# A change to a kernel

A Trainium2 kernel in raw Bass. Each change is traced through the code before it is run; then its result is given, and at the end why.

## The kernel

This version passes the check below. Parts that the changes do not touch are left out, as marked.

~~~python
from contextlib import ExitStack
import numpy as np
import concourse.bass as bass
from concourse import mybir
F32 = mybir.dt.float32
F32R = mybir.dt.float32r
BF16 = mybir.dt.bfloat16
I32 = mybir.dt.int32
ALU = mybir.AluOpType
ACT = mybir.ActivationFunctionType
AX = mybir.AxisListType
P = 128
B, L, D = 8, 256, 256
LK = 1601
H, HD = 16, 128
KVC, QC, R = 64, 96, 64
LOOKBACK = 8
NE, O = 8, 256
# ... lines 19 to 21 left out
DC = D // P
TPB = L // P
TILES = B * TPB
HG = 4
GPT = H // HG
GROUPS = TILES * GPT
SLOTS = TPB * GPT
# ... lines 29 to 35 stand in the diff
NOWHERE = 8192.0
RANKS = D + 2 * NE
def kernel_program(nc, x, ctx_t, itok, w_kvc, w_dq, w_uq_t, w_qr, w_uk_t, w_kr, w_uv_t, w_o,
                   gate_w, gate_b, expert_w, expert_b, rope, w_kvc_t, out):
    with ExitStack() as ctx:
        def sb(name, shape, dt=F32):
            return ctx.enter_context(nc.sbuf_tensor(name, shape, dt))
        def sem(name):
            return ctx.enter_context(nc.semaphore(name))
        slots = nc.dram_tensor("slots", (NE * CAP, ROW), F32)
        halves = nc.dram_tensor("halves", (2 * NS * P, D), F32)
        psum = ctx.enter_context(nc.psum_tensor("psum", [P, 8 * 512], F32))
        bank = [psum[:, 512 * i:512 * i + 512] for i in range(8)]
        x_all = sb("x_all", [P, TILES, D])
# ... lines 50 to 52 left out
        we_hi, we_lo = sb("we_hi", [P, DC, NE * O], F32R), sb("we_lo", [P, DC, NE * O], F32R)
# ... lines 54 to 61 stand in the diff
        wcat = sb("wcat", [P, DC, P])
# ... lines 63 to 78 left out
        def S(name):
            if name not in block_sems:
                block_sems[name] = sem(name)
            return block_sems[name]
# ... lines 83 to 91 left out
        xT_hi = [sb(f"xT_hi{i}", [P, DC, P], F32R) for i in range(2)]
        xT_lo = [sb(f"xT_lo{i}", [P, DC, P], F32R) for i in range(2)]
# ... lines 94 to 101 stand in the diff
        ctxT = tmp("ctxT", [P, DC, B, P])
        wkvcT = tmp("wkvcT", [KVC, D])
        wuqT = tmp("wuqT", [P, H, QC])
        wukT = tmp("wukT", [P, H, KVC])
        wqr = tmp("wqr", [QC, H, R])
# ... lines 107 to 113 stand in the diff
        table_probe = tmp("table_probe", [P, 1])
# ... lines 115 to 121 stand in the diff
        veps_all = tmp("veps_all", [P, TILES])
# ... lines 123 to 129 stand in the diff
        X_PARTS = [slice(0, TPB), slice(TPB, 6), slice(6, 11), slice(11, TILES)]
        def norm_stats(dve, ts):
            for t in range(ts.start, ts.stop):
                dve.bn_stats(st_all[:, t, :], x_all[:, t, :]).then_inc(S("st_done"), 1)
# ... lines 134 to 141 left out
        def _(sp):
            def load_x(i):
                ts = X_PARTS[i]
# ... lines 145 to 186 left out
        def _(pool):
            pool.memset(half_neg[:], -0.5).then_inc(S("half_set"), 1)
            pool.memset(ident[:], 0.0).then_inc(S("ident_zero"), 1)
            pool.iota(kidx_i[:], [[1, P]], base=0, channel_multiplier=0).then_inc(S("iota_done"), 1)
            pool.wait_ge(S("ident_zero"), 1)
# ... lines 192 to 198 stand in the diff
            pool.dma_start(wg[:], gate_w.rearrange("(c p) n -> p c n", p=P)).then_inc(S("ld_eb_wg"), 16)
            pool.wait_ge(S("half_set"), 1)
            pool.wait_ge(S("veps_done"), 1)
            pool.tensor_tensor(rstd_all[:, 0:TPB], veps_all[:, 0:TPB], half_neg[:, 0:TPB], ALU.pow).then_inc(S("rstd_done"), 1)
            pool.dma_start(eb[:], expert_b.rearrange("e (a n) -> (e a) n", n=P)).then_inc(S("ld_eb_wg"), 16)
            pool.wait_ge(S("veps_done"), 2)
            ts = X_PARTS[1]
# ... lines 206 to 223 left out
        def _(dve):
# ... lines 225 to 263 left out
            dve.tensor_scalar(flag[:], bank[5][0:1, 0:1], float(P), None, ALU.is_ge).then_inc(S("flag_done"), 1)
            dve.wait_ge(S("ld_x1"), 16)
            norm_stats(dve, X_PARTS[1])
# ... lines 267 to 281 stand in the diff
                dve.wait_ge(S("wq_hi_done"), i + 1)
                dve.tensor_tensor(wq_lo[:, 8 * i:8 * i + 8, 0:KVC],
                                  bank[4 + i][0:QC, :].rearrange("p (h n) -> p h n", h=8),
                                  wq_hi[:, 8 * i:8 * i + 8, 0:KVC].bitcast(F32), ALU.subtract).then_inc(S("wq_lo_done"), 1)
# ... lines 286 to 326 left out
        def gb(name, shape, dt=F32):
            return general_mem.enter_context(nc.sbuf_tensor(name, shape, dt))
# ... lines 329 to 339 left out
        o_l = gb("o_l", [P, H * KVC])
# ... lines 341 to 346 stand in the diff
        qT = [sb(f"qT{i}", [P, HG, P]) for i in range(2)]
# ... lines 348 to 353 left out
        oT_hi = [sb(f"oT_hi{i}", [P, 2, P], F32R) for i in range(2)]
# ... lines 355 to 366 stand in the diff
        passed, weighed = sb("passed", [P, NJ, NE - 1]), sb("weighed", [P, NJ, NE - 1])
# ... lines 368 to 374 stand in the diff
        general_names = [
# ... lines 376 to 380 left out
        names = ["q_done", "qT_done", "s_done", "pT_done", "pv_done", "y_done", "xT_done", "gate_done", "e_done",
                 "nope_copied", "qT_sb", "exp_done", "pT_sb", "oT_hi_done", "xT_hi_done", "relu_done",
                 "rope_parts", "score_max", "recip_done", "oT_lo_done", "x2_done",
# ... lines 384 to 396 stand in the diff
            if not isinstance(n, int) or n > 0:
                eng.wait_ge(m[name], n)
# ... lines 399 to 462 left out
        def we_high(act, n):
            c, cols = expert_piece(n)
# ... lines 465 to 467 left out
        def we_low(pool, n):
            c, cols = expert_piece(n)
# ... lines 470 to 472 left out
        FOLDS, EXPERT_PIECES = PAIRS // 2, DC * NE // 2
# ... lines 474 to 484 stand in the diff
            return isinstance(i, int) and i >= FIRST_JOB_SLOT
        def x2_of(tile):
            return x_all[:, bass.ds(tile, 1), :].rearrange("p a d -> p (a d)")
# ... lines 488 to 495 left out
        def mm3(pe, out_ap, l_hi, l_lo, r_hi, r_lo, start=True, stop=True):
            pe.matmul(out_ap, l_hi, r_hi, start=start, stop=False)
            pe.matmul(out_ap, l_hi, r_lo, start=False, stop=False)
            return pe.matmul(out_ap, l_lo, r_hi, start=False, stop=stop)
# ... lines 500 to 508 left out
        def tiles(eng, batch_steps, tile_steps):
            with eng.Fori(0, B) as b:
                batch_steps(b)
                for j in range(TPB):
                    tile_steps(b, j, TPB * b + j)
# ... lines 514 to 520 stand in the diff
            sp.dma_start(rope_l[:], rope.rearrange("(c p) (a n) -> p c a n", p=P, a=2)).then_inc(m["g_rope_ld"], 16)
# ... lines 522 to 535 left out
        def general_pe(pe):
            for n in range(FOLDS):
                fold_o(pe, n)
            for n in range(1, B):
                x_turn(pe, n)
# ... lines 541 to 547 stand in the diff
                    for c in range(DC):
                        mm = pe.matmul(bank[n][0:KVC, 0:w], wkvc[:, c, :], ctx_l[:, c, at:at + w], start=(c == 0), stop=(c == DC - 1))
                mm.then_inc(m["g_kvT_mm"], 1)
                pe.wait_ge(m["g_kvT_sb"], 4 * (b + 1))
                for k, _ in CHUNKS:
                    at = KVC * (k % 8)
# ... lines 554 to 563 left out
            def tile(b, j, t):
# ... lines 565 to 602 left out
                for c in range(DC):
                    mm = gate_product(pe, c, 0, B_X)
# ... lines 605 to 611 stand in the diff
# ... lines 612 to 614 left out
        def general_act(act):
# ... lines 616 to 628 left out
            def tile(b, j, t):
# ... lines 630 to 646 left out
                for e in range(NE):
                    act.wait_ge(m["g_acc"], NE * t + e)
                    act.activation(eout[0][:, 0, :], bank[e // 2][:, O * (e % 2):O * (e % 2) + O], ACT.Relu,
                                   scale=gates[0][:, e:e + 1]).then_inc(m["g_relu"], 1)
            tiles(act, batch, tile)
        def general_pool(pool):
            for i in (2, 3):
# ... lines 654 to 660 stand in the diff
            pool.iota(le_l[:].bitcast(I32), [[1, LP]], base=0, channel_multiplier=0).then_inc(m["g_const"], 1)
# ... lines 662 to 665 left out
        def general_dve(dve, carry_wait, top_two):
# ... lines 667 to 671 left out
            for n in range(1, B):
# ... lines 673 to 679 stand in the diff
# ... lines 680 to 704 left out
            def tile(b, j, t):
# ... lines 706 to 767 left out
                for e in range(NE):
# ... lines 769 to 773 left out
                    dve.tensor_tensor(acc[0][:], x2_g[:] if e == 0 else acc[0][:], eout[0][:, 0, :], ALU.add
                                      ).then_inc(m["g_acc"], 1)
# ... lines 776 to 810 stand in the diff
                if g == 1 and live(t - 2, TILES):
# ... lines 812 to 851 left out
                if g == 0 and live(t - 2, TILES):
# ... lines 853 to 857 left out
# ... lines 858 to 863 stand in the diff
# ... lines 864 to 886 left out
                if live(i - 2, GROUPS):
# ... lines 888 to 895 left out
# ... lines 896 to 921 stand in the diff
        def _(act):
            def exps(i, r, half):
                for h in range(2 * half, 2 * half + 2):
# ... lines 925 to 941 stand in the diff
                if isinstance(i, int) and i == 0:
# ... lines 943 to 951 left out
                if live(i - 2, GROUPS):
                    at_least(act, "pT_done", i - 1)
                    at_least(act, "pv_done", i - 3)
                    act.copy(pT[r][:], B_PT[:, :].rearrange("p (h n) -> p h n", h=HG)).then_inc(m["pT_sb"], 1)
                if g == 0 and live(t - 2, TILES):
# ... lines 957 to 962 stand in the diff
                    at_least(act, "qT_done", i)
                    act.copy(q_sb[1 - r][:, :, 0:KVC],
                             B_Q[:, :].rearrange("p (h n) -> p h n", h=HG)[:, :, 0:KVC]).then_inc(m["nope_copied"], 1)
# ... lines 966 to 977 left out
                if live(i - 2, GROUPS):
# ... lines 979 to 1004 stand in the diff
        def _(pool):
            def slot(b, k):
# ... lines 1007 to 1021 left out
                        pool.tensor_tensor(rstd2[:], veps2[:], half_neg[:, 0:1], ALU.pow).then_inc(m["rstd2_done"], 1)
# ... lines 1023 to 1030 left out
                    pool.tensor_tensor(rstd2[:], veps2[:], half_neg[:, 0:1], ALU.pow).then_inc(m["rstd2_done"], 1)
# ... lines 1032 to 1051 left out
                if g == 2 and live(tq, TILES):
                    at_least(pool, "mask_step", 4 * tq + 1)
                    pool.sem_inc(m["waits_passed"], 1)
                    pool.tensor_scalar(m_before[:], kidx[:], seg_t[:, 1:2], NEG, ALU.is_lt, ALU.mult).then_inc(m["mask_step"], 1)
                if g == 3 and live(tq, TILES):
# ... lines 1057 to 1085 stand in the diff
        def _(dve):
# ... lines 1087 to 1090 left out
            def top_two(step_sem, tile, steps=range(7), z=B_E):
                n = 6 * tile
                for step in steps:
# ... lines 1094 to 1106 left out
                    elif step == 3:
                        dve.tensor_tensor_scan(eq_cum[:], ones8[:], eq2[:], 0.0, ALU.mult, ALU.add).then_inc(m[step_sem], 1)
                    elif step == 4:
                        dve.scalar_tensor_tensor(out=eq_in[:], in0=eq_cum[:], scalar=need[:], in1=eq2[:],
# ... lines 1111 to 1117 stand in the diff
                dve.wait_ge(step, 1)
                dve.tensor_tensor(begun[:], counts[:, :].unsqueeze(2).to_broadcast([P, NE, NS]),
                                  block_at[:, :].unsqueeze(1).to_broadcast([P, NE, NS]), ALU.is_gt).then_inc(step, 1)
                dve.tensor_scalar(last_row[:], counts[:], float(-P), 0.0, ALU.add, ALU.max).then_inc(step, 1)
                dve.wait_ge(step, 3)
                dve.tensor_reduce(blocks[:], begun[:], AX.X, ALU.add).then_inc(step, 1)
                dve.tensor_tensor(last_row[:], last_row[:], region[:], ALU.add).then_inc(step, 1)
                dve.wait_ge(step, 5)
# ... lines 1126 to 1133 stand in the diff
                dve.tensor_reduce(job_expert[:], passed[:], AX.X, ALU.add)
                dve.tensor_tensor(weighed[:], passed[:], skip_rows[:, 0:NE - 1].unsqueeze(1).to_broadcast(shape),
# ... lines 1136 to 1141 stand in the diff
                dve.scalar_tensor_tensor(out=job_skip[:], in0=job_no[:], scalar=float(P), in1=job_skip[:], op0=ALU.mult,
                                         op1=ALU.add).then_inc(step, 1)
                dve.wait_ge(step, 13)
                dve.tensor_reduce(job_last[:], weighed[:], AX.X, ALU.add).then_inc(step, 1)
                dve.tensor_scalar(job_region[:], job_expert[:], float(CAP), None, ALU.mult)
                dve.tensor_scalar(job_cols[:], job_expert[:], float(O), None, ALU.mult)
                dve.wait_ge(step, 14)
                dve.scalar_tensor_tensor(out=job_row[:], in0=job_last[:], scalar=last_row[:, 0:1], in1=job_skip[:],
                                         op0=ALU.add, op1=ALU.min).then_inc(m["table_done"], 1)
                dve.wait_ge(m["table_done"], 1)
# ... lines 1152 to 1183 stand in the diff
                if live(i - 3, GROUPS):
# ... lines 1185 to 1208 left out
                    dve.tensor_copy(v_cur[:], kv.rearrange("p a n -> p (a n)")).then_inc(m["v_ready"], 1)
# ... lines 1210 to 1215 stand in the diff
                    at_least(dve, "s_done", i + 1)
# ... lines 1217 to 1263 left out
                        dve.tensor_scalar(gates[t % 2][:], gt2[:], 0.5, None, ALU.mult).then_inc(m["gates_ready"], 1)
                if g == 3 and live(t - 2, TILES) and gathered(t - 2):
# ... lines 1266 to 1277 left out
                    dve.tensor_tensor(filled[:], B_E[:, RANKS + NE:RANKS + 2 * NE], filled[:], ALU.add).then_inc(m["placed"], 1)
# ... lines 1279 to 1287 stand in the diff
            with dve.If(near == 1):
# ... lines 1289 to 1327 stand in the diff
_INS = ["x", "ctx_t", "itok", "w_kvc", "w_dq", "w_uq_t", "w_qr", "w_uk_t", "w_kr", "w_uv_t", "w_o",
        "gate_w", "gate_b", "expert_w", "expert_b", "rope", "w_kvc_t"]
def rope_table():
    half = R // 2
# ... lines 1332 to 1356 left out
~~~

## The check

Each version is built for the chip and then run in the instruction-level simulator with its race detector on. The run must end, and the outputs must be finite and agree with the reference within bounds. A version can fail by a data race, a semaphore race, a deadlock, NaN or inf, wrong values, a read of memory that it has not written, or a refusal by the build. The simulator fills memory that was never written with NaN and refuses most reads of bytes that still belong to an earlier tile. The race detector takes semaphore waits and drains, with what follows from them, as order. Queue order serves between TensorE's matmuls and transposes, except in the row-tile case below; on another engine it does not order a compute instruction's write after an earlier compute instruction's read, whatever the distance. It also counts as data races, when nothing orders them, two engines on one PSUM bank and 32-partition quadrant, reads included; two matmuls from different row tiles of one tiling mode into one bank and quadrant; and two Pool instructions in which different Q7 cores both read or both write the same 16 partitions, the cores being counted from each operand's start partition. A wait on an engine's compute instruction covers its earlier compute instructions. Most reads of SBUF or PSUM bytes last written under another tensor's name are refused, padding included.

## Change 1, to the kernel above

~~~diff
--- before.py
+++ after.py
@@ -29,7 +29,9 @@
 PAIRS = H // 2
 KCH = -(-LK // P)
 BIG = 3e38
-NS = 14
+NS = 13
+DENSE = GPT * (TILES - NS)
+RING = 8
 CAP = NS * P
 ROW = D + 2
 NJ = TPB * NS + NE - 1
@@ -54,8 +56,8 @@
         wg = sb("wg", [P, DC, NE])
         wg_hl = sb("wg_hl", [P, DC, 2, NE], F32R)
         gate_bias = sb("gate_bias", [P, NE])
-        bias3 = sb("bias3", [3, NE * O], BF16)
-        ones3 = sb("ones3", [3, P], BF16)
+        bias2 = sb("bias2", [2, NE * O], F32R)
+        ones2 = sb("ones2", [2, P], F32R)
         ident = sb("ident", [P, P])
         kidx = sb("kidx", [P, P])
         ropeq = sb("ropeq", [P, TPB, 2, R])
@@ -94,8 +96,8 @@
         logit, top8, need = sb("logit", [P, NE]), sb("top8", [P, NE]), sb("need", [P, 1])
         eq2, eq_cum, eq_in, gt2 = sb("eq2", [P, NE]), sb("eq_cum", [P, NE]), sb("eq_in", [P, NE]), sb("gt2", [P, NE])
         gates = [sb(f"gates{i}", [P, NE]) for i in range(2)]
-        eout = [sb(f"eout{i}", [P, 2, O]) for i in range(2)]
-        acc = [sb(f"acc{i}", [P, D]) for i in range(2)]
+        eout = [sb("eout0", [P, 2, O])]
+        acc = [sb("acc0", [P, D])]
         prep_only = ExitStack()
         def tmp(name, shape, dt=F32):
             return prep_only.enter_context(nc.sbuf_tensor(name, shape, dt))
@@ -107,7 +109,7 @@
         ropek = tmp("ropek", [P, 2, R])
         ka, kb = tmp("ka", [P, B // 2, R]), tmp("kb", [P, B // 2, R])
         eb = tmp("eb", [16, P])
-        eb_r = tmp("eb_r", [16, 2, P])
+        ones2_f = tmp("ones2_f", [2, P])
         in_lo, in_both = tmp("in_lo", [P, TILES]), tmp("in_both", [P, TILES])
         row_ok = tmp("row_ok", [P, 1])
         ones_col = tmp("ones_col", [P, 1])
@@ -115,7 +117,7 @@
         kidx_i = tmp("kidx_i", [P, P], I32)
         token_i, region_i = tmp("token_i", [P, TILES], I32), tmp("region_i", [P, NE], I32)
         job_no_i, block_at_i = tmp("job_no_i", [P, NJ], I32), tmp("block_at_i", [P, NS], I32)
-        tmp("ring_room", [P, 26 * P])
+        tmp("ring_room", [P, 20 * P])
         wdq = tmp("wdq", [P, DC, QC])
         st_all = tmp("st_all", [P, TILES, 6])
         mv_all = tmp("mv_all", [P, TILES, 2])
@@ -123,7 +125,7 @@
         rstd_all = tmp("rstd_all", [P, TILES])
         xn = [tmp(f"xn{i}", [P, TPB, D]) for i in range(2)]
         xnT = tmp("xnT", [P, DC, TPB * P])
-        eb3 = tmp("eb3", [16, 3, P], BF16)
+        eb2 = tmp("eb2", [16, 2, P], F32R)
         wuvT = tmp("wuvT", [P, H, KVC])
         wo_raw = tmp("wo_raw", [P, H, D])
         we_raw = tmp("we_raw", [P, DC, NE * O])
@@ -192,7 +194,7 @@
             pool.affine_select(out=ident[:], in_=ident[:], compare_op=ALU.not_equal, fill=1.0, base=0,
                                pattern=[[-1, P]], channel_multiplier=1).then_inc(S("ident_done"), 1)
             pool.memset(ones_col[:], 1.0).then_inc(S("ones_set"), 1)
-            pool.memset(ones3[:], 1.0).then_inc(S("ones_set"), 1)
+            pool.memset(ones2_f[:], 1.0).then_inc(S("ones_set"), 1)
             pool.memset(ones8[:], 1.0).then_inc(S("ones_set"), 1)
             pool.dma_start(ropek[:], rope[0:P, :].rearrange("p (a n) -> p a n", a=2)).then_inc(S("ld_rope"), 16)
             pool.dma_start(seg_i[:], itok).then_inc(S("ld_seg"), 16)
@@ -267,15 +269,13 @@
             add_eps(dve, X_PARTS[1])
             dve.wait_ge(S("ld_eb_wg"), 32)
             dve.tensor_copy(wg_hl[:, :, 0, :], wg[:]).then_inc(S("wg_done"), 1)
-            dve.tensor_copy(eb3[:, 0, :], eb[:]).then_inc(S("eb_step"), 1)
+            dve.tensor_copy(eb2[:, 0, :], eb[:]).then_inc(S("eb_step"), 1)
             dve.wait_ge(S("wg_done"), 1)
             dve.tensor_tensor(wg_hl[:, :, 1, :], wg[:], wg_hl[:, :, 0, :].bitcast(F32), ALU.subtract).then_inc(S("wg_done"), 1)
-            for r in range(2):
-                dve.wait_ge(S("eb_step"), 2 * r + 1)
-                src = eb[:] if r == 0 else eb_r[:, 0, :]
-                dve.tensor_tensor(eb_r[:, r, :], src, eb3[:, r, :], ALU.subtract).then_inc(S("eb_step"), 1)
-                dve.wait_ge(S("eb_step"), 2 * r + 2)
-                dve.tensor_copy(eb3[:, r + 1, :], eb_r[:, r, :]).then_inc(S("eb_step"), 1)
+            dve.wait_ge(S("eb_step"), 1)
+            dve.tensor_tensor(eb2[:, 1, :], eb[:], eb2[:, 0, :].bitcast(F32), ALU.subtract).then_inc(S("eb_step"), 1)
+            dve.wait_ge(S("ones_set"), 3)
+            dve.tensor_copy(ones2[:], ones2_f[:]).then_inc(S("eb_step"), 1)
             dve.wait_ge(S("wqr_hi_done"), 1)
             dve.tensor_tensor(wq_lo[:, :, KVC:P], wqr[:], wq_hi[:, :, KVC:P].bitcast(F32), ALU.subtract).then_inc(S("wq_lo_done"), 1)
             for i in range(2):
@@ -341,6 +341,9 @@
         x2_g = gb("x2_g", [P, D])
         oT_hi_l, oT_lo_l = gb("oT_hi_l", [P, PAIRS, P], F32R), gb("oT_lo_l", [P, PAIRS, P], F32R)
         general_mem.close()
+        late_mem = ExitStack()
+        half = [late_mem.enter_context(nc.sbuf_tensor(f"half{i}", [P, NS, D], F32)) for i in range(2)]
+        late_mem.close()
         q_sb = [sb(f"q_sb{i}", [P, HG, P]) for i in range(2)]
         rope_a = [sb(f"rope_a{i}", [P, HG, R]) for i in range(2)]
         rope_b = [sb(f"rope_b{i}", [P, HG, R]) for i in range(2)]
@@ -355,12 +358,14 @@
         oT_lo = [sb(f"oT_lo{i}", [P, 2, P], F32R) for i in range(2)]
         m_after, m_before = sb("m_after", [P, P]), sb("m_before", [P, P])
         mask = [sb(f"mask{i}", [P, P]) for i in range(2)]
-        wanted = [sb(f"wanted{i}", [P, ROW]) for i in range(4)]
-        jx_hi = [sb(f"jx_hi{i}", [P, DC, P], F32R) for i in range(2)]
-        jx_lo = [sb(f"jx_lo{i}", [P, DC, P], F32R) for i in range(2)]
-        jout = [sb(f"jout{i}", [P, D]) for i in range(4)]
-        jidx = [sb(f"jidx{i}", [P, 1], I32) for i in range(4)]
-        is_high = [sb(f"is_high{i}", [P, 1]) for i in range(4)]
+        acc += [sb(f"acc{i}", [P, D]) for i in (1, 2)]
+        eout += [sb(f"eout{i}", [P, 2, O]) for i in (1, 2, 3)]
+        wanted = [sb(f"wanted{i}", [P, ROW]) for i in range(RING)]
+        jx_hi = [sb(f"jx_hi{i}", [P, DC, P], F32R) for i in range(4)]
+        jx_lo = [sb(f"jx_lo{i}", [P, DC, P], F32R) for i in range(4)]
+        jout = [sb(f"jout{i}", [P, D]) for i in range(RING)]
+        jidx = [sb(f"jidx{i}", [P, 1], I32) for i in range(RING)]
+        is_high = [sb(f"is_high{i}", [P, 1]) for i in range(RING)]
         counts, blocks, blocks_to = sb("counts", [P, NE]), sb("blocks", [P, NE]), sb("blocks_to", [P, NE])
         begun = sb("begun", [P, NE, NS])
         skip_rows, last_row, row_step = sb("skip_rows", [P, NE]), sb("last_row", [P, NE]), sb("row_step", [P, NE])
@@ -368,7 +373,6 @@
         job_expert, job_skip, job_last = sb("job_expert", [P, NJ]), sb("job_skip", [P, NJ]), sb("job_last", [P, NJ])
         job_region, job_seen, job_drop = sb("job_region", [P, NJ]), sb("job_seen", [P, NJ]), sb("job_drop", [P, NJ])
         job_row, job_cols = sb("job_row", [P, NJ], I32), sb("job_cols", [P, NJ], I32)
-        half = [sb(f"half{i}", [P, NS, D]) for i in range(2)]
         B_Q, B_E, B_QT, B_PT, _, _, B_Y, B_X = bank
         B_S = [bank[4 + i].rearrange("p (h n) -> p h n", h=HG) for i in range(2)]
         B_O = B_X
@@ -384,13 +388,13 @@
                  "ln_step", "x2n_done", "xT_lo_done", "gates_ready", "gate_step", "logit_part", "qc_split", "mask_step",
                  "v_ready", "x_normed", "x_turned", "x_columns", "latent_mm", "latent_sb", "wo_hi_done",
                  "wo_lo_done", "fold_o_mm", "we_hi_done", "we_lo_done", "qc_hi_done", "waits_passed",
-                 "rope_joined", "prob_normed", "rstd2_done", "acc_step", "out_stored0", "out_stored1",
+                 "rope_joined", "prob_normed", "rstd2_done", "acc_step", "dense_stored",
                  "chosen", "rank_done", "place_step", "placed", "token_set", "sent0", "sent1", "table_step", "table_done",
-                 "ld_job0", "ld_job1", "ld_job2", "ld_job3", "jT_done", "jx_hi_done", "jx_lo_done", "jidx_done", "is_high_done",
-                 "je_done", "jrelu_done", "put0", "put1", "put2", "put3", "half_added", "sum_stored",
+                 *(f"ld_job{i}" for i in range(RING)), *(f"put{i}" for i in range(RING)), "jT_done", "jx_hi_done", "jx_lo_done", "jidx_done", "is_high_done",
+                 "je_done", "jrelu_done", "half_added", "sum_stored",
                  *(f"ld_half{i}" for i in range(8))]
         m = {n: sem(n) for n in names}
-        shared = ("latent", "fold", "wo_", "we_", "x_", "waits", "logit", "out_stored", "sent", "ld_", "put", "sum_stored")
+        shared = ("latent", "fold", "wo_", "we_", "x_", "waits", "logit", "dense_stored", "sent", "ld_", "put", "sum_stored")
         near_only = [n for n in names if not n.startswith(shared)]
         m.update({n: m[near] for n, near in zip(general_names, near_only)})
         def at_least(eng, name, n):
@@ -474,11 +478,19 @@
         def piece_of(i, count):
             return isinstance(i, int) and 0 <= i < count
         main = ctx.enter_context(nc.Block())
-        EXPERT_BANKS = [bank[4], bank[5]]
-        FIRST_JOB_SLOT = GROUPS + 2
-        IN_SLOTS = 4
-        JOB_TURNED = [B_QT, B_PT]
-        SUM_PARTS = [slice(4 * n, min(4 * n + 4, NS)) for n in range(4)]
+        Z = [bank[4], bank[5]]
+        FIRST_JOB_SLOT = GROUPS + 1
+        IN_SLOTS = 5
+        EARLY_DENSE = GPT
+        JOB_TURNED = [B_QT, B_Q, B_PT, B_X]
+        SUM_PARTS = [slice(0, 4), slice(4, 8), slice(8, 11), slice(11, NS)]
+        def job_bank(j):
+            return 1 if j < EARLY_DENSE - 1 else (j - EARLY_DENSE + 1) % 2
+        def dense_bank(f):
+            return 0 if f < EARLY_DENSE else (job_bank(NJ - 1) + 1 + f - EARLY_DENSE) % 2
+        def bank_free(eng, n_job, n_dense):
+            at_least(eng, "jrelu_done", n_job)
+            at_least(eng, "relu_done", n_dense)
         def gathered(tile):
             return not isinstance(tile, int) or tile < NS
         def job_slot(i):
@@ -514,7 +526,7 @@
         def no_steps(*_):
             pass
         def general_sp(sp):
-            sp.wait_ge(S("ld_bias3"), 48)
+            sp.wait_ge(S("ld_bias"), 32)
             sp.wait_ge(m["latent_mm"], B - 1)
             sp.wait_ge(m["fold_o_mm"], FOLDS)
             sp.wait_ge(m["we_lo_done"], EXPERT_PIECES)
@@ -541,7 +553,7 @@
                 latent(pe, n)
             pe.wait_ge(m["latent_sb"], B - 1)
             pe.wait_ge(m["we_lo_done"], EXPERT_PIECES)
-            pe.wait_ge(S("ld_bias3"), 48)
+            pe.wait_ge(S("ld_bias"), 32)
             def batch(b):
                 pe.wait_ge(m["g_ctx_ld"], 32 * (b + 1))
                 for n, (at, w) in enumerate(PIECES):
@@ -605,7 +617,7 @@
                 mm.then_inc(m["g_gate_mm"], 1)
                 for kc in range(GPT):
                     cols = slice(512 * kc, 512 * kc + 512)
-                    pe.matmul(bank[kc][:, :], ones3[:], bias3[:, cols], start=True, stop=False)
+                    pe.matmul(bank[kc][:, :], ones2[:], bias2[:, cols], start=True, stop=False)
                     for c in range(DC):
                         mm = mm3(pe, bank[kc][:, :], xT_hi[0][:, c, :], xT_lo[0][:, c, :], we_hi[:, c, cols], we_lo[:, c, cols],
                                  start=False, stop=(c == DC - 1))
@@ -654,7 +666,7 @@
                 late_rstd(pool, i)
             for n in range(EXPERT_PIECES):
                 we_low(pool, n)
-            pool.wait_ge(S("ld_bias3"), 48)
+            pool.wait_ge(S("ld_bias"), 32)
             pool.wait_ge(m["latent_mm"], B - 1)
             pool.wait_ge(m["fold_o_mm"], FOLDS)
             pool.wait_ge(m["we_lo_done"], EXPERT_PIECES)
@@ -673,7 +685,7 @@
                 if n < B - 1:
                     x_norm(dve, n + 1)
                 latent_copy(dve, n)
-            dve.wait_ge(S("ld_bias3"), 48)
+            dve.wait_ge(S("ld_bias"), 32)
             dve.wait_ge(m["latent_mm"], B - 1)
             dve.wait_ge(m["latent_sb"], B - 1)
             dve.wait_ge(m["fold_o_mm"], FOLDS)
@@ -776,35 +788,67 @@
             tiles(dve, batch, tile)
         @main.tensor
         def _(pe):
-            def job_turn(j):
-                pe.wait_ge(m[f"ld_job{j % 4}"], 16 * (j // 4 + 1))
+            def turn(j):
+                pe.wait_ge(m[f"ld_job{j % RING}"], 16 * (j // RING + 1))
                 if j == 0:
                     pe.wait_ge(m["qT_sb"], GROUPS)
                 if j == 1:
+                    pe.wait_ge(m["nope_copied"], GROUPS)
+                    pe.wait_ge(m["rope_parts"], GROUPS)
+                if j == 2:
                     pe.wait_ge(m["pT_sb"], GROUPS)
-                at_least(pe, "jx_lo_done", j - 1)
+                if j == 3:
+                    pe.wait_ge(m["oT_lo_done"], GROUPS)
+                at_least(pe, "jx_lo_done", j - 3)
                 for c in range(DC):
-                    mm = pe.transpose(JOB_TURNED[j % 2][:, P * c:P * c + P], wanted[j % 4][:, P * c:P * c + P], ident[:])
+                    mm = pe.transpose(JOB_TURNED[j % 4][:, P * c:P * c + P], wanted[j % RING][:, P * c:P * c + P], ident[:])
                 mm.then_inc(m["jT_done"], 1)
+            def product(j):
+                at = pe.value_load(job_cols[0:1, j:j + 1], min_val=0, max_val=O * (NE - 1))
+                pe.wait_ge(m["jx_lo_done"], j + 1)
+                if j == 0:
+                    pe.wait_ge(m["score_max"], 2 * GROUPS)
+                if j < EARLY_DENSE:
+                    bank_free(pe, j if j < EARLY_DENSE - 1 else 0, EARLY_DENSE if j == EARLY_DENSE - 1 else 0)
+                else:
+                    bank_free(pe, j - 1, 0)
+                cols = bass.ds(at, O)
+                z = Z[job_bank(j)][:, 0:O]
+                pe.matmul(z, ones2[:], bias2[:, cols], start=True, stop=False)
+                for c in range(DC):
+                    mm = mm3(pe, z, jx_hi[j % 4][:, c, :], jx_lo[j % 4][:, c, :], we_hi[:, c, cols], we_lo[:, c, cols],
+                             start=False, stop=(c == DC - 1))
+                mm.then_inc(m["je_done"], 1)
             def job(j):
                 if j == 0:
                     pe.wait_ge(m["table_done"], 1)
-                    pe.wait_ge(S("ld_bias3"), 48)
+                    turn(0)
+                    turn(1)
+                    product(0)
+                    turn(2)
+                else:
+                    if j + 2 < NJ:
+                        turn(j + 2)
+                    product(j)
+            def dense(f):
+                kc, j = f % GPT, (NS + f // GPT) % 2
+                if f == 0:
+                    pe.wait_ge(S("ld_bias"), 32)
                     pe.wait_ge(m["we_lo_done"], EXPERT_PIECES)
-                    pe.wait_ge(m["score_max"], 2 * GROUPS)
-                    job_turn(0)
-                at = pe.value_load(job_cols[0:1, j:j + 1], min_val=0, max_val=O * (NE - 1))
-                if j + 1 < NJ:
-                    job_turn(j + 1)
-                pe.wait_ge(m["jx_lo_done"], j + 1)
-                at_least(pe, "jrelu_done", j - 1)
-                cols = bass.ds(at, O)
-                z = EXPERT_BANKS[j % 2][:, 0:O]
-                pe.matmul(z, ones3[:], bias3[:, cols], start=True, stop=False)
+                    pe.wait_ge(m["score_max"], 2 * GROUPS - 2)
+                elif f < EARLY_DENSE:
+                    bank_free(pe, 0, f)
+                elif f < EARLY_DENSE + 2:
+                    bank_free(pe, NJ - 1 + f - EARLY_DENSE, 0)
+                else:
+                    bank_free(pe, 0, f - 1)
+                cols = slice(512 * kc, 512 * kc + 512)
+                z = Z[dense_bank(f)]
+                pe.matmul(z, ones2[:], bias2[:, cols], start=True, stop=False)
                 for c in range(DC):
-                    mm = mm3(pe, z, jx_hi[j % 2][:, c, :], jx_lo[j % 2][:, c, :], we_hi[:, c, cols], we_lo[:, c, cols],
+                    mm = mm3(pe, z, xT_hi[j][:, c, :], xT_lo[j][:, c, :], we_hi[:, c, cols], we_lo[:, c, cols],
                              start=False, stop=(c == DC - 1))
-                mm.then_inc(m["je_done"], 1)
+                mm.then_inc(m["e_done"], 1)
             def slot(b, k):
                 i, g, t = SLOTS * b + k, k % GPT, TPB * b + k // GPT
                 r = k % 2
@@ -858,6 +902,8 @@
                     for c in range(DC):
                         mm = pe.transpose(B_E[:, P * c:P * c + P], row[j][:, P * c:P * c + P], ident[:])
                     mm.then_inc(m["xT_done"], 1)
+                if isinstance(i, int) and GROUPS <= i < GROUPS + EARLY_DENSE:
+                    dense(i - GROUPS)
                 if g == 2 and live(t - 2, TILES) and gathered(t - 2):
                     at_least(pe, "chosen", t - 1)
                     pe.matmul(B_E[:, RANKS:RANKS + NE], before16[:], chosen16[:], start=True, stop=True)
@@ -896,26 +942,13 @@
                     mm.then_inc(m["pv_done"], 1)
                 if job_slot(i):
                     job(i - FIRST_JOB_SLOT)
-            def dense(fd):
-                kc, j = fd % GPT, (fd // GPT) % 2
-                if fd < 2:
-                    pe.wait_ge(m["jrelu_done"], NJ - 1 + fd)
-                else:
-                    pe.wait_ge(m["relu_done"], fd - 1)
-                cols = slice(512 * kc, 512 * kc + 512)
-                z = EXPERT_BANKS[(NJ + fd) % 2]
-                pe.matmul(z, ones3[:], bias3[:, cols], start=True, stop=False)
-                for c in range(DC):
-                    mm = mm3(pe, z, xT_hi[j][:, c, :], xT_lo[j][:, c, :], we_hi[:, c, cols], we_lo[:, c, cols],
-                             start=False, stop=(c == DC - 1))
-                mm.then_inc(m["e_done"], 1)
             near = pe.value_load(flag[0:1, 0:1], min_val=0, max_val=1)
             with pe.If(near == 1):
                 walk(pe, slot)
                 for j in range(IN_SLOTS, NJ):
                     job(j)
-                for fd in range(GPT * (TILES - NS)):
-                    dense(fd)
+                for f in range(EARLY_DENSE, DENSE):
+                    dense(f)
             with pe.Else():
                 general_pe(pe)
         @main.scalar
@@ -925,17 +958,32 @@
                     e = act.activation(prob[r][:, h, :], nsc[r][:, h, :], ACT.Exp, bias=nmax[r][:, h:h + 1], scale=-1.0,
                                        accum_out=psum_h[r][:, h:h + 1])
                 return e
-            def job_relu(j):
+            def job_high(j):
+                act.wait_ge(m["jT_done"], j + 1)
+                at_least(act, "je_done", j - 3)
+                act.copy(jx_hi[j % 4][:], JOB_TURNED[j % 4][:, 0:D].rearrange("p (c n) -> p c n", c=DC)
+                         ).then_inc(m["jx_hi_done"], 1)
+            def job(j):
+                if j == 0:
+                    job_high(0)
+                    job_high(1)
+                if 0 < j and j + 2 < NJ:
+                    job_high(j + 2)
                 act.wait_ge(m["je_done"], j + 1)
-                at_least(act, f"put{j % 4}", 16 * (j // 4))
-                act.activation(jout[j % 4][:], EXPERT_BANKS[j % 2][:, 0:O], ACT.Relu, scale=0.5).then_inc(m["jrelu_done"], 1)
-            def job(j):
-                act.wait_ge(m["jT_done"], j + 1)
-                at_least(act, "je_done", j - 1)
-                act.copy(jx_hi[j % 2][:], JOB_TURNED[j % 2][:, 0:D].rearrange("p (c n) -> p c n", c=DC)
-                         ).then_inc(m["jx_hi_done"], 1)
-                if j > 0:
-                    job_relu(j - 1)
+                at_least(act, f"put{j % RING}", 16 * (j // RING))
+                act.activation(jout[j % RING][:], Z[job_bank(j)][:, 0:O], ACT.Relu, scale=0.5).then_inc(m["jrelu_done"], 1)
+                if j == 0:
+                    job_high(2)
+            def dense(f):
+                kc, tile = f % GPT, NS + f // GPT
+                act.wait_ge(m["e_done"], f + 1)
+                if kc == 0:
+                    act.wait_ge(m["gates_ready"], tile - NS + 1)
+                at_least(act, "acc_step", 2 * (f - 3))
+                for e in range(2):
+                    a = act.activation(eout[f % 4][:, e, :], Z[dense_bank(f)][:, O * e:O * e + O], ACT.Relu,
+                                       scale=gates[tile % 2][:, 2 * kc + e:2 * kc + e + 1])
+                a.then_inc(m["relu_done"], 1)
             def slot(b, k):
                 i, g, t = SLOTS * b + k, k % GPT, TPB * b + k // GPT
                 r = k % 2
@@ -957,6 +1005,8 @@
                     j = (k // GPT) % 2
                     at_least(act, "xT_done", t - 1)
                     at_least(act, "gate_done", t - 3)
+                    if isinstance(t, int) and t - 2 == NS + 2:
+                        act.wait_ge(m["e_done"], GPT)
                     act.copy(xT_hi[j][:], B_E[:, 0:D].rearrange("p (c n) -> p c n", c=DC)).then_inc(m["xT_hi_done"], 1)
                 if live(i + 1, GROUPS):
                     at_least(act, "rope_parts", i + 2)
@@ -979,26 +1029,17 @@
                     at_least(act, "pv_done", i - 1)
                     at_least(act, "y_done", i - 3)
                     act.copy(oT_hi[r][:], B_O[:, 0:D].rearrange("p (q n) -> p q n", q=2)).then_inc(m["oT_hi_done"], 1)
+                if isinstance(i, int) and GROUPS <= i < GROUPS + EARLY_DENSE:
+                    dense(i - GROUPS)
                 if job_slot(i):
                     job(i - FIRST_JOB_SLOT)
-            def dense(fd):
-                kc, tile, r = fd % GPT, NS + fd // GPT, fd % 2
-                act.wait_ge(m["e_done"], fd + 1)
-                if kc == 0:
-                    act.wait_ge(m["gates_ready"], tile - NS + 1)
-                at_least(act, "acc_step", 2 * (fd - 1))
-                for e in range(2):
-                    a = act.activation(eout[r][:, e, :], EXPERT_BANKS[(NJ + fd) % 2][:, O * e:O * e + O], ACT.Relu,
-                                       scale=gates[tile % 2][:, 2 * kc + e:2 * kc + e + 1])
-                a.then_inc(m["relu_done"], 1)
             near = act.value_load(flag[0:1, 0:1], min_val=0, max_val=1)
             with act.If(near == 1):
                 walk(act, slot)
                 for j in range(IN_SLOTS, NJ):
                     job(j)
-                job_relu(NJ - 1)
-                for fd in range(GPT * (TILES - NS)):
-                    dense(fd)
+                for f in range(EARLY_DENSE, DENSE):
+                    dense(f)
             with act.Else():
                 general_act(act)
         @main.gpsimd
@@ -1057,29 +1098,18 @@
                     at_least(pool, "mask_step", 4 * tq + 3)
                     at_least(pool, "score_max", 2 * (i - 3))
                     pool.tensor_tensor(mask[(k // GPT + 1) % 2][:], m_before[:], m_after[:], ALU.add).then_inc(m["mask_step"], 1)
-                if job_slot(i):
-                    job(i - FIRST_JOB_SLOT)
+                if job_slot(i - 1):
+                    job(i - 1 - FIRST_JOB_SLOT)
             def job(j):
                 pool.wait_ge(m["jidx_done"], j + 1)
                 pool.wait_ge(m["jrelu_done"], j + 1)
-                pool.indirect_dma_start(halves.ap(), bass.IndirectOffsetOnAxis(jidx[j % 4][:, 0:1], 0), jout[j % 4][:], None,
-                                        bounds_check=2 * NS * P - 1, oob_is_err=False).then_inc(m[f"put{j % 4}"], 16)
-            def dense(fd):
-                kc, j, tile, r = fd % GPT, (fd // GPT) % 2, NS + fd // GPT, fd % 2
-                pool.wait_ge(m["relu_done"], fd + 1)
-                if kc > 0:
-                    pool.wait_ge(m["acc_step"], 2 * fd)
-                pool.tensor_tensor(acc[j][:], x_all[:, tile, :] if kc == 0 else acc[j][:], eout[r][:, 0, :],
-                                   ALU.add).then_inc(m["acc_step"], 1)
-                pool.wait_ge(m["acc_step"], 2 * fd + 1)
-                pool.tensor_tensor(acc[j][:], acc[j][:], eout[r][:, 1, :], ALU.add).then_inc(m["acc_step"], 1)
+                pool.indirect_dma_start(halves.ap(), bass.IndirectOffsetOnAxis(jidx[j % RING][:, 0:1], 0), jout[j % RING][:], None,
+                                        bounds_check=2 * NS * P - 1, oob_is_err=False).then_inc(m[f"put{j % RING}"], 16)
             near = pool.value_load(flag[0:1, 0:1], min_val=0, max_val=1)
             with pool.If(near == 1):
                 walk(pool, slot)
-                for j in range(IN_SLOTS, NJ):
+                for j in range(IN_SLOTS - 1, NJ):
                     job(j)
-                for fd in range(GPT * (TILES - NS)):
-                    dense(fd)
             with pool.Else():
                 general_pool(pool)
         @main.vector
@@ -1111,7 +1141,7 @@
                                                  op0=ALU.is_le, op1=ALU.mult).then_inc(m[step_sem], 1)
                     elif step == 5:
                         dve.tensor_tensor(gt2[:], gt2[:], eq_in[:], ALU.add).then_inc(m[step_sem], 1)
-            def job_table():
+            def count_blocks():
                 step = m["table_step"]
                 dve.wait_ge(m["placed"], NS)
                 dve.tensor_tensor(counts[:], filled[:], region[:], ALU.subtract).then_inc(step, 1)
@@ -1126,8 +1156,10 @@
                 dve.tensor_tensor_scan(blocks_to[:], ones8[:], blocks[:], 0.0, ALU.mult, ALU.add).then_inc(step, 1)
                 dve.tensor_scalar(skip_rows[:], blocks[:], float(-P), float(CAP), ALU.mult, ALU.add).then_inc(step, 1)
                 dve.tensor_tensor(row_step[:, 0:NE - 1], last_row[:, 1:NE], last_row[:, 0:NE - 1], ALU.subtract).then_inc(step, 1)
+            shape = [P, NJ, NE - 1]
+            def experts_of_jobs():
+                step = m["table_step"]
                 dve.wait_ge(step, 8)
-                shape = [P, NJ, NE - 1]
                 dve.tensor_tensor(passed[:], job_no[:, :].unsqueeze(2).to_broadcast(shape),
                                   blocks_to[:, 0:NE - 1].unsqueeze(1).to_broadcast(shape), ALU.is_ge).then_inc(step, 1)
                 dve.wait_ge(step, 9)
@@ -1136,6 +1168,8 @@
                                   ALU.mult).then_inc(step, 1)
                 dve.wait_ge(step, 10)
                 dve.tensor_reduce(job_skip[:], weighed[:], AX.X, ALU.add).then_inc(step, 1)
+            def rows_of_jobs():
+                step = m["table_step"]
                 dve.wait_ge(step, 11)
                 dve.tensor_tensor(weighed[:], passed[:], row_step[:, 0:NE - 1].unsqueeze(1).to_broadcast(shape),
                                   ALU.mult).then_inc(step, 1)
@@ -1152,32 +1186,43 @@
                 dve.tensor_tensor(job_seen[:], job_skip[:], job_row[:], ALU.subtract).then_inc(step, 1)
                 dve.wait_ge(step, 15)
                 dve.tensor_scalar(job_drop[:], job_seen[:], token[:, 0:1], NOWHERE, ALU.is_gt, ALU.mult).then_inc(step, 1)
+            def prepare(j):
+                if j == 0:
+                    dve.wait_ge(m["table_step"], 16)
+                dve.wait_ge(m[f"ld_job{j % RING}"], 16 * (j // RING + 1))
+                at_least(dve, f"put{j % RING}", 16 * (j // RING))
+                dve.tensor_scalar(is_high[j % RING][:], wanted[j % RING][:, D + 1:ROW], job_region[:, j:j + 1], float(NS * P),
+                                  ALU.is_lt, ALU.mult).then_inc(m["is_high_done"], 1)
+                dve.wait_ge(m["jx_hi_done"], j + 1)
+                at_least(dve, "je_done", j - 3)
+                dve.tensor_tensor(jx_lo[j % 4][:], JOB_TURNED[j % 4][:, 0:D].rearrange("p (c n) -> p c n", c=DC),
+                                  jx_hi[j % 4][:].bitcast(F32), ALU.subtract).then_inc(m["jx_lo_done"], 1)
+                dve.wait_ge(m["is_high_done"], j + 1)
+                dve.scalar_tensor_tensor(out=jidx[j % RING][:], in0=is_high[j % RING][:], scalar=job_drop[:, j:j + 1],
+                                         in1=wanted[j % RING][:, D:D + 1], op0=ALU.add, op1=ALU.add).then_inc(m["jidx_done"], 1)
             def job(j):
                 if j == 0:
-                    dve.wait_ge(m["table_step"], 16)
-                dve.wait_ge(m[f"ld_job{j % 4}"], 16 * (j // 4 + 1))
-                at_least(dve, f"put{j % 4}", 16 * (j // 4))
-                dve.tensor_scalar(is_high[j % 4][:], wanted[j % 4][:, D + 1:ROW], job_region[:, j:j + 1], float(NS * P), ALU.is_lt,
-                                  ALU.mult).then_inc(m["is_high_done"], 1)
-                dve.wait_ge(m["jx_hi_done"], j + 1)
-                at_least(dve, "je_done", j - 1)
-                dve.tensor_tensor(jx_lo[j % 2][:], JOB_TURNED[j % 2][:, 0:D].rearrange("p (c n) -> p c n", c=DC),
-                                  jx_hi[j % 2][:].bitcast(F32), ALU.subtract).then_inc(m["jx_lo_done"], 1)
-                dve.wait_ge(m["is_high_done"], j + 1)
-                dve.scalar_tensor_tensor(out=jidx[j % 4][:], in0=is_high[j % 4][:], scalar=job_drop[:, j:j + 1],
-                                         in1=wanted[j % 4][:, D:D + 1], op0=ALU.add, op1=ALU.add).then_inc(m["jidx_done"], 1)
-            def add_halves():
-                for n, ts in enumerate(SUM_PARTS):
-                    for h in range(2):
-                        dve.wait_ge(m[f"ld_half{2 * n + h}"], 16)
-                        at_least(dve, "half_added", 2 * n + h)
-                        dve.tensor_tensor(x_all[:, ts, :], x_all[:, ts, :], half[h][:, ts, :], ALU.add).then_inc(m["half_added"], 1)
+                    prepare(0)
+                    prepare(1)
+                if j + 2 < NJ:
+                    prepare(j + 2)
+            def dense(f):
+                kc, n = f % GPT, f // GPT
+                dve.wait_ge(m["relu_done"], f + 1)
+                for e in range(2):
+                    at_least(dve, "acc_step", 2 * f + e)
+                    dve.tensor_tensor(acc[n][:], x2_of(NS + n) if kc == 0 and e == 0 else acc[n][:], eout[f % 4][:, e, :],
+                                      ALU.add).then_inc(m["acc_step"], 1)
+            def add_halves(n):
+                ts = SUM_PARTS[n]
+                for h in range(2):
+                    dve.wait_ge(m[f"ld_half{2 * n + h}"], 16)
+                    at_least(dve, "half_added", 2 * n + h)
+                    dve.tensor_tensor(x_all[:, ts, :], x_all[:, ts, :], half[h][:, ts, :], ALU.add).then_inc(m["half_added"], 1)
             def slot(b, k):
                 i, g, t = SLOTS * b + k, k % GPT, TPB * b + k // GPT
                 r = k % 2
                 bv = b + (k - 2) // SLOTS
-                if isinstance(i, int) and i == GROUPS:
-                    job_table()
                 if g == 1 and live(t - 2, TILES):
                     at_least(dve, "gate_done", t - 1)
                     top_two("gate_step", t - 2, [0])
@@ -1210,6 +1255,8 @@
                 if g == 0 and live(t - 2, TILES):
                     j = (k // GPT) % 2
                     at_least(dve, "xT_hi_done", t - 1)
+                    if isinstance(t, int) and t - 2 == NS + 2:
+                        dve.wait_ge(m["e_done"], GPT)
                     dve.tensor_tensor(xT_lo[j][:], B_E[:, 0:D].rearrange("p (c n) -> p c n", c=DC), xT_hi[j][:].bitcast(F32),
                                       ALU.subtract).then_inc(m["xT_lo_done"], 1)
                 if live(i, GROUPS):
@@ -1279,9 +1326,17 @@
                 if g == 3 and live(t - 1, TILES):
                     j = (k // GPT - 1) % 2
                     at_least(dve, "rstd2_done", t)
-                    at_least(dve, f"sent{j}", 32 * (b + (k // GPT - 1) // 2))
+                    if isinstance(t, int) and t - 1 >= NS:
+                        dve.wait_ge(m[f"sent{j}"], 32 * len(range(j, NS, 2)))
+                        dve.wait_ge(m["xT_done"], t - 2)
+                    else:
+                        at_least(dve, f"sent{j}", 32 * (b + (k // GPT - 1) // 2))
                     dve.tensor_scalar(row[j][:, 0:D], x2_of(t - 1), mv2[:, 0:1], rstd2[:], ALU.subtract, ALU.mult
                                       ).then_inc(m["x2n_done"], 1)
+                if isinstance(i, int) and GPT * NS + 8 <= i < GPT * NS + 11:
+                    (count_blocks, experts_of_jobs, rows_of_jobs)[i - GPT * NS - 8]()
+                if isinstance(i, int) and GROUPS < i <= GROUPS + EARLY_DENSE:
+                    dense(i - GROUPS - 1)
                 if job_slot(i):
                     job(i - FIRST_JOB_SLOT)
             near = dve.value_load(flag[0:1, 0:1], min_val=0, max_val=1)
@@ -1289,39 +1344,47 @@
                 walk(dve, slot)
                 for j in range(IN_SLOTS, NJ):
                     job(j)
-                add_halves()
+                for f in range(EARLY_DENSE, DENSE):
+                    dense(f)
+                    if f % 2 == 0 and f > EARLY_DENSE:
+                        add_halves((f - EARLY_DENSE) // 2 - 1)
+                add_halves(3)
             with dve.Else():
                 general_dve(dve, carry_wait, top_two)
         @main.sync
         def _(sp):
-            for r in range(3):
-                sp.dma_start(bias3[r:r + 1, :], eb3[:, r, :]).then_inc(S("ld_bias3"), 16)
+            for r in range(2):
+                sp.dma_start(bias2[r:r + 1, :].bitcast(F32), eb2[:, r, :].bitcast(F32)).then_inc(S("ld_bias"), 16)
             near = sp.value_load(flag[0:1, 0:1], min_val=0, max_val=1)
             with sp.If(near == 1):
                 sp.wait_ge(S("padded"), 16 * NE)
                 for j in range(TPB):
-                    sp.wait_ge(m[f"sent{j}"], 32 * (NS // TPB))
+                    sp.wait_ge(m[f"sent{j}"], 32 * len(range(j, NS, TPB)))
                 sp.wait_ge(m["table_done"], 1)
                 for j in range(NJ):
                     at = sp.value_load(job_row[0:1, j:j + 1], min_val=0, max_val=NE * CAP - P)
-                    at_least(sp, "jT_done", j - 3)
-                    at_least(sp, "jidx_done", j - 3)
-                    sp.dma_start(wanted[j % 4][:], slots.ap()[bass.ds(at, P), :]).then_inc(m[f"ld_job{j % 4}"], 16)
-                for j in range(4):
-                    sp.wait_ge(m[f"put{j}"], 16 * len(range(j, NJ, 4)))
+                    at_least(sp, "jT_done", j - RING + 1)
+                    at_least(sp, "jidx_done", j - RING + 1)
+                    sp.dma_start(wanted[j % RING][:], slots.ap()[bass.ds(at, P), :]).then_inc(m[f"ld_job{j % RING}"], 16)
+                    if j == 16:
+                        sp.wait_ge(m["acc_step"], 2 * GPT)
+                        sp.dma_start(out[NS], acc[0][:]).then_inc(m["dense_stored"], 16)
+                for j in range(RING):
+                    sp.wait_ge(m[f"put{j}"], 16 * len(range(j, NJ, RING)))
                 for n, ts in enumerate(SUM_PARTS):
                     for h in range(2):
                         rows = slice(P * (NS * h + ts.start), P * (NS * h + ts.stop))
                         sp.dma_start(half[h][:, ts, :], halves.ap()[rows, :].rearrange("(t p) d -> p t d", p=P)
                                      ).then_inc(m[f"ld_half{2 * n + h}"], 16)
                 for n, ts in enumerate(SUM_PARTS):
+                    if n == 2:
+                        sp.wait_ge(m["acc_step"], 4 * GPT)
+                        sp.dma_start(out[NS + 1], acc[1][:]).then_inc(m["dense_stored"], 16)
                     sp.wait_ge(m["half_added"], 2 * n + 2)
                     sp.dma_start(out[ts].rearrange("t p d -> p t d"), x_all[:, ts, :]).then_inc(m["sum_stored"], 16)
-                for n in range(TPB):
-                    sp.wait_ge(m["acc_step"], 2 * GPT * (n + 1))
-                    sp.dma_start(out[NS + n], acc[n][:]).then_inc(m[f"out_stored{n}"], 16)
-                for n in range(TPB):
-                    sp.wait_ge(m[f"out_stored{n}"], 16)
+                sp.wait_ge(m["acc_step"], 6 * GPT)
+                sp.dma_start(out[NS + 2], acc[2][:]).then_inc(m["dense_stored"], 16)
+                sp.wait_ge(m["dense_stored"], 48)
                 sp.wait_ge(m["sum_stored"], 16 * len(SUM_PARTS))
             with sp.Else():
                 general_sp(sp)
~~~

### Trace

1. The diff in order.
 - Constants: NS 14 to 13, so NJ = 2*13+7 = 33, CAP = 1664, DENSE = 4*(16-13) = 12, RING = 8.
 - bias3/ones3 (BF16, three rows) become bias2/ones2 (F32R, two rows); eb3 becomes eb2; ones2_f is new.
 - eout0 and acc0 stay early; acc1, acc2 and eout1..3 are allocated late. ring_room shrinks from 26*P to 20*P.
 - half0/half1 move into late_mem, closed at once, so later tensors overlay them.
 - wanted, jout, jidx, is_high become rings of 8; jx_hi, jx_lo rings of 4.
 - Semaphores: dense_stored, ld_job0..7, put0..7; out_stored goes.
 - Banks: Z = bank 4 and 5; job_bank, dense_bank; JOB_TURNED = banks 2, 0, 3, 7.
 - PE, Act, DVE: dense for f 0..3 inside the walk, the rest after; Pool dense moves to DVE.
 - DVE: table split in three; row waits; add_halves interleaved. SP: the new load, store and half order.

2. Bias. eb2[:,0,:] is written by DVE as F32R from eb, eb_step 1. The wait eb_step 1 precedes the subtraction (eb_step 2). ones_set reaches 3 after ones_col, ones2_f and ones8, all Pool increments, then ones2 is copied (eb_step 3). SP copies eb2 rows to bias2[r:r+1], both sides bitcast to F32, 2 x 16 = 32, matching ld_bias 32. SP's order after eb_step lies at the block boundary, as before. DMA through F32 bitcast writes an F32R matmul operand; bytes under the name bias2. Does any unshown line wait eb_step 5? The count now ends at 3, not 5; no printed wait uses it. The matmul pairs F32R with F32R, K=2 and M=128. Closed on the printed lines.

3. half in late_mem. General memory and half occupy the same region; then q_sb, rope_a and so on are placed over half. SP loads half after all put waits. Which later tensors lie under half? Each half is 13*256*4 = 13312 bytes, together 26624. From late_mem's start: q_sb 2*2048 = 4096; rope_a and rope_b 4*1024 = 4096; qT 4096, total 12288; then lines 348 to 353 left out, which hold nsc, prob, pT or similar, HG*P*4 = 2048 each and two each. Three such pairs make 24576; oT_hi and oT_lo 4*1024 bring 28672. The range probably ends before acc1 and wanted. These are attention tensors, all idle once jobs have run.

4. Are they really finished, by order, when half is written? SP waits put0..7 full, which implies jrelu, je, all jx_lo, and the first jobs' waits: qT_sb GROUPS, nope_copied GROUPS, rope_parts GROUPS, pT_sb GROUPS, oT_lo_done GROUPS, score_max 2*GROUPS. PE's je_done on job 32 covers its y matmuls reading oT; Act's jrelu covers its exps. Pool's put follows mask steps. If mask tensors were reached (512 bytes each), Pool and DVE reads are earlier on queues whose later compute increments are waited: rstd2_done by DVE, jidx_done by Pool. DVE is covered by jidx_done. Closed for ordering.

5. "A read of bytes last written under another tensor's name is refused": half is DMA-written in parts [ts] before DVE reads of the same parts. Parts 0:4, 4:8, 8:11, 11:13 cover 13. In add_halves(n) DVE waits ld_half{2n+h}. DMA halves rows: P*(NS*h+ts.start). All written. If acc1/acc2/eout1..3 lay under half, dense f>=4 would clash: the half load runs concurrently with acc[1] accumulation. The sizes decide: region to acc1 = q_sb 4096 + rope 4096 + qT 4096 + (348-353) + oT_hi 2048 + oT_lo 2048 + m_after, m_before 1024 + mask 1024 = 18432 plus the left-out six lines. They need 8192 bytes: exactly 26624. Names used elsewhere and absent from the print: nsc [P,HG,P] x2 = 4096, prob x2 = 4096, pT x2 = 4096. That is 12288, giving 30720, unless some are declared early. The position of acc after masks looks chosen; the six lines are the right number for them. Closed on names in the print.

6. Space. Late tensors: old wanted 4*1032 = 4128, jx 4*1024, jout 4096, halves 2*14336 = 28672. New: wanted 8256, jx 8192, jout 8192, acc +1 (net), eout +2: net change 4128+4096+4096+1024+4096 = 17440 growth against 28672 removed. The prep region shrinks by 3072. The late tensors' total falls; likely no shortage. But the ring's writes must not hit prep memory still in use: ring_room exists so that rings overlay dead tensors; SP's first wanted load waits table_done, long after x turns. acc1 is first written after jobs. eout1..3 are first written at walk step GROUPS+1. we_raw and wo_raw are read by we_high/we_low and folds during the early walk; eout1 is written by Act in dense(1) after e_done, which follows PE's we_lo_done wait. Reads in wo folds are covered by y matmuls. What early-walk tensors lie under q_sb etc. changed too: the late tensors start where half did before the walk, same as earlier start, so their layout is unchanged until acc1. After mask, acc/eout now push wanted up by 2*1024+3*2048 = 8192. Small tensors counts, begun, job tables come at least 8192+8256+8192+8192+64 bytes past mask, whereas before it was at least 4128+4096+4096+32. counts is written at slot 60 by count_blocks: long after the early walk.

7. passed, weighed: [P,33,7]. ring_room is adjusted; in prep memory wuvT, wo_raw lie beyond it.

8. Walk slots. GROUPS = 64; FIRST_JOB_SLOT = 65; IN_SLOTS 5 gives 65..69. Dense slots 64..67 on PE/Act, 65..68 on DVE. PE dense(0) at slot 64 writes Z[0] = bank 4, needing xT of tile 13. Tile 13 transposed at g == 0, t-2 = 13, slot 60: xT_hi[1], (13+0)%2 = 1, matches j = (NS+0)%2 = 1. Does PE dense wait xT_lo_done? The gate product of tile 13 at slot 61 or so uses both halves and waits. Tile 15 at slot 68 overwrites xT_hi[1]: guarded by e_done GPT = 4 at t-2 == 15 = NS+2. DVE equally. Good. Tile 14 in xT[0] for f 4..7, tile 15 in xT[1] for f 8..11.

9. Bank 4 at slot 64: scores for even groups, last i=62. score_max 2*GROUPS-2 = 126 covers i = 62 if two increments come per group. Both DVE score steps of 62 done. Job 0 goes to Z[1] (bank 5): waits 128. Jobs 1,2 to bank 1 index Z[1], jrelu j; dense 1..3 to Z[0], relu f. Job 3: job_bank = 0, waits relu 4. Job 4: bank 1, waits jrelu 3, i.e. jobs 0..2. Job 5: bank 0, jrelu 4. Job 32: (29)%2 = 1. dense 4: (1+1+0)%2 = 0, last used by job 31; wait jrelu 32. dense 5: bank 1, jrelu 33. dense 6: relu 5. Correct.

10. PE job 0 at slot 65 is issued before PE dense(1)? In slot, dense precedes job. Job 0 waits table_done (DVE slot 62). Turn 0 needs ld_job0, which needs sent counts: j=0 7*32, j=1 6*32. Turn 1 writes bank 0 after nope_copied and rope_parts 64; turn 2 bank 3 after pT_sb 64; that Act copy is at i-2 = 63, slot 65, before its job. Turn 3 is called in job(1), slot 66: writes bank 7, waits oT_lo_done 64. Last oT copy is for group 63, slot 65 or 66; it precedes DVE's job on that slot.

11. Bank 7 is B_X, B_O; is it used by the walk after slot 66? B_E = bank[1] holds gates; B_Y bank 6. PE dependence on oT_lo 64 at slot 66, before job(1): if oT_lo is done on DVE in slot 66, before its job step, no cycle. y of group 63 follows in PE slot 66 or 67.

12. DVE: job(0) does prepare(0), prepare(1), prepare(2) in slot 65. prepare(2) waits jx_hi 3, Act: job_high(2) after job 0's Relu, which waits je_done 1: PE product(0) needs jx_lo 1, fine. PE turn(2) waits pT_sb 64 from Act slot 65, before Act job. Act's steps at slot 65 wait, through PE's counts, only on DVE slots up to 65. Does turn(1) wait on rope_parts 64: slot 62 or so. PE product(0) waits score_max 128: DVE s of 63, slot 63. DVE dense(0) in slot 65 waits relu 1, Act slot 64. Act dense(0) waits gates_ready tile-NS+1 = 1: gates only for tiles not gathered; tile 13 gates at slot 61. Fine. Act dense(1) at 65 waits acc_step 2*(1-3) negative, skipped. Dense(3): acc_step 0. Dense(4): acc_step 2, done. No cycle.

13. Pool: job_slot(i-1): Pool job(0) at slot 66, ..., job 3 at slot 69, then range(4, NJ). The walk must cover slots 66..69 in Python ints; i-1 with i symbolic is a register expression and isinstance int fails, harmless. In Pool's slot, late work of tile 15 (rstd2 at slot 67) precedes. PE gate etc. unaffected.

14. gates[tile%2]: tile 15 writes gates[1] at about slot 70 while Act dense 0..3 read gates[1] for tile 13. Gates for tile 15 come at t-2 = 15, slot 69/70. Act's last read of gates[1] is dense(3), slot 67. DVE dense(3) at slot 68 waits relu 4 before, so DVE is ordered. Closed. Tile 14 gates[0].

15. row reuse: tiles 13..15 skip scatters; row[j] tile 13 (j=1) waits sent1 = 32*6 = 192, xT_done 12; tile 15 waits xT_done 14, i.e. tile 13 read. Tile 14, row[0]: sent0 224, xT_done 13. Each covers t-1-2's transpose.

16. x2_of(NS+n) on DVE reads x_all written by DVE (x2_done), with x2n waits between. out[NS] store: acc_step 8 after f=3; acc0 is early memory. SP at j=16 waits acc_step 8, met at slot 68; no cycle. acc_step 16, 24 fit; add_halves at f=6,8,10 gives n=0,1,2, then 3. SP at n==2 waits acc_step 16: f=7 comes before add_halves(1) at f=8. Half loads all issued earlier. dense_stored 48 = 3 stores; only the final value is waited. Race-free.

17. Ring of 8: SP load j waits jT_done j-7 and jidx_done j-7, i.e. job j-8. prepare waits put 16*(j//8). Act put likewise. jx rings of 4: je_done j-3 covers job j-4. PE turn j waits jx_lo j-3, covering bank reuse by job j-4, read by Act and DVE. Good.

18. Weighing: the riskiest new access is the half load over dead attention memory beside acc1/acc2; it closes by the put waits and sizes, as far as printed. With NS=13 fewer tiles are gathered, and CAP follows it. The forecast is a pass, with remaining doubt in the left-out layout.

Verdict before the run: it passes the check (chance of passing: 69 in 100).

### Result

The version failed with a data race.

~~~text
RaceCondition: Single-core race (core 0)
WRITE(wanted6) without proper synchronization with prior op READ(eb2) that updates ld_bias to 16, but this WRITE only waited on ld_bias >= 0. Both are SDMA packets (numbered per (queue, engine) ring, over the whole run, in the order their producers registered them): prior is packets on HWDGE queue of SP (qSPDynamicHW) engines 0,1,2,3,4,5,6,7,8,9,10,11,12,13,14,15 (#21 on engine 0); current is packets on HWDGE queue of SP (qSPDynamicHW) engines 0,1,2,3,4,5,6,7,8,9,10,11,12,13,14,15 (#29 on engine 0): the two DMAs spray these bytes over their engines differently (or the simulator does not know w [cut]
Prior Instruction I-7505 :  SP DMACopy out=[dt.float32@bias2_set:[[2048, 1], [128, 16], [1, 128]]] in=[dt.float32@eb2_set:[[256, 16], [1, 1], [1, 128]]] queue=qSPDynamicHW mode=Copy oob_is_err=True cce_op=AluOpType.bypass single_packet=False ant_dge_precooked=False  update:S[ld_bias]+=16
Current Instruction I-7619 :  SP DMACopy out=[dt.float32@wanted6_set:[[258, 128], [1, 258]], R64[SP_bcreg0_lo:SP_bcreg0_hi]] in=[dt.float32@slots_set:R[SP_tmp_7617][[258, 128], [1, 258]], R64[SP_bcreg0_lo:SP_bcreg0_hi]] queue=qSPDynamicHW mode=Copy oob_is_err=True cce_op=AluOpType.bypass single_packet=False ant_dge_precooked=True  update:S[ld_job6]+=16
~~~

## Trying a fix

The message pairs two DMAs of SP: the prior one, #21 on engine 0, reads eb2 for bias2 and updates ld_bias to 16; the current one, #29, writes wanted6, having waited on ld_bias >= 0 only. The text is cut after its remark on spraying. The prep tensor eb2 is freed, and the ring of eight now likely lays wanted6 on its bytes; `RING = 8`, together with acc and eout placed ahead of it, sets this off. Load 6 asks for jT_done -1, hence nothing. SP waits padded, sent and table_done, none of which counts ld_bias; the waits on it stand in PE's dense(0) and the general branch. Queue order is no cure across differing sprays. SP itself must wait for ld_bias 32, both rows, before its first wanted load, which covers every slot of the ring.

~~~diff
--- before.py
+++ after.py
@@ -1358,4 +1358,5 @@
             near = sp.value_load(flag[0:1, 0:1], min_val=0, max_val=1)
             with sp.If(near == 1):
+                sp.wait_ge(S("ld_bias"), 32)
                 sp.wait_ge(S("padded"), 16 * NE)
                 for j in range(TPB):
~~~

The count 32 is the full sum of the two row DMAs, so both reads of eb2 have ended before any wanted load is issued, and PE, Act and DVE inherit that through ld_job. The DMAs complete without help from another engine, so no deadlock can follow, and no space is added. What remains is a second overlay fault among left-out tensors, such as another prep tensor below the longer rings or acc1 beside half; that keeps the forecast short of certain. Chance of passing: 83 in 100.

The patched version passed the check.

The pass confirms that SP's wait for 32 orders both reads of `eb2` before the `wanted` loads; the patched version was not run on a chip. It cures the fault. It gives up only an overlap of those loads with the bias copies, which also start ahead of the walk. The print shows no further place to mend. Which load lies on `eb2` in the layout rests, beyond the message, on left-out lines.

## Why change 1 failed

The deciding rule is in the DMA page of the Trainium skill: nothing orders DMAs across engines, and a completion semaphore at its full count does. Within one engine's queue an earlier read does precede a later write, but the spraying may differ. Loads with j >= 8 had inherited the wait through `jT_done`, since PE waits in `dense(0)` before turn 0. Before the change, `eb3` likely lay under `half`, whose loads wait for every put and so for job 0's `ld_bias3`. On a chip the order is missing too, yet the small copies start before the whole attention walk; real damage is unlikely and not run.

The trace in hindsight. Step 6 took elapsed time for order with "long after x turns", and its list of prep tensors with late readers named `we_raw` and `wo_raw` but not `eb2`. Step 2 counted `ld_bias` to 32 but never asked who waits before `eb2`'s memory is reused. The print showed `eb2` in prep memory, no wait of SP on `ld_bias` between its copies and the loads, and the first eight loads skipping `jT_done`. Step 18 called the `half` load the riskiest new access, but the run failed at a first-round `wanted` load.

Step 6 had found that `wanted` moves 8192 bytes up; `wanted6` starts at least another 6 * 1032 = 6192 higher. Prep memory before `eb2` shrinks by 3072 for `ring_room` and by 512 net for `eb_r` and `ones2_f`; step 6 counted only the 3072. In the kernel before the change the first four loads lacked the wait as well. Step 3's "probably ends" and step 5's guess at left-out sizes closed nothing, though the patched version passed with that layout. The runs showed no second fault.

To carry over. When rings grow or move over closed preparation memory, list each earlier access to that memory, DMAs included, and find what orders it before the new first writes. For a DMA its full completion count in their wait chain does it, as in this kernel; an earlier read before a later write within one ring is ordered without it. Look first at the first RING loads, whose reuse waits are zero or negative.
